# A change to a kernel

A Trainium2 kernel in raw Bass. Each change is traced through the code before it is run; then its result is given, and at the end why.

## The inputs

From the reference program:

~~~python
kernel_name = 'mk_hybrid_d1_jaxref_r8_64bb93'
~~~

The reference program's inputs, by name, type and shape:

~~~text
L0_attn_a_x: float32 [8, 512, 128]
L0_attn_a_Wq: float32 [128, 128]
L0_attn_a_Wk: float32 [128, 128]
L0_attn_a_Wv: float32 [128, 128]
L0_attn_a_Wb: float32 [16, 128]
L0_attn_a_Wo: float32 [128, 128]
L0_attn_a_conv_q: float32 [128, 4]
L0_attn_a_conv_k: float32 [128, 4]
L0_attn_a_conv_v: float32 [128, 4]
L0_attn_a_o_norm_w: float32 [8]
L0_attn_b_Wq: float32 [128, 128]
L0_attn_b_Wk: float32 [128, 128]
L0_attn_b_Wv: float32 [128, 128]
L0_attn_b_Wo: float32 [128, 128]
L0_attn_b_bo: float32 [128]
L0_ffn_Wg: float32 [128, 8]
L0_ffn_W1: float32 [8, 128, 256]
L0_ffn_W2: float32 [8, 256, 128]
~~~

## The kernel

This version passes the check below. Parts that the changes do not touch are left out, as marked.

~~~python
from contextlib import ExitStack
import concourse.bass as bass
from concourse import mybir
F32 = mybir.dt.float32
F32R = mybir.dt.float32r
I32 = mybir.dt.int32
ALU = mybir.AluOpType
ACT = mybir.ActivationFunctionType
AX_X = mybir.AxisListType.X
B, L, D = 8, 512, 128
H, HD = 16, 8
KC = 4
# ... lines 13 to 20 left out
O_GROUPS = ((0, 6), (6, 12), (12, NB))
# ... lines 22 to 26 left out
GROUPS = ((6,), (7, 8), (9, 10), (11, 12), (13, 14))
SPARSE = [r for group in GROUPS for r in group]
DENSE = [r for r in range(2 * NCH) if r not in SPARSE]
GROUP_OF = {r: g for g, group in enumerate(GROUPS) for r in group}
TILE = 128
ROOM = [NT * len(group) + TILE for group in GROUPS]
TILES = [2 * NT * len(group) // TILE + E for group in GROUPS]
FIRST_TILE = [sum(TILES[:g]) for g in range(len(GROUPS) + 1)]
# ... lines 35 to 40 stand in the diff
    return not isinstance(count, int) or count > 0
def held(eng, count):
    return count if isinstance(count, int) else eng.snap(eng.to_reg(count))
def bc(ap, axis, n):
    ap = ap.unsqueeze(axis)
# ... lines 46 to 48 left out
def build(nc, d, out):
    with ExitStack() as ctx:
# ... lines 51 to 54 left out
        ident = sb("ident", [128, 128])
        ones_block = sb("ones_block", [128, 128])
# ... lines 57 to 59 left out
        wqkv = sb("wqkv", [128, 3, D])
        wtap_h = sb("wtap_h", [128, 3 * KC + 1, D], F32R)
        wtap_l = sb("wtap_l", [128, 3 * KC + 1, D], F32R)
# ... lines 63 to 87 left out
        xnT_h = sb("xnT_h", [128, B, KC - 1 + CH], F32R)
        xnT_l = sb("xnT_l", [128, B, KC - 1 + CH], F32R)
# ... lines 90 to 105 left out
        wtap = prod_mem[:, 0:(3 * KC + 1) * D].rearrange("p (k f) -> p k f", f=D)
# ... lines 107 to 111 left out
        group_size = max(end - first for first, end in O_GROUPS)
# ... lines 113 to 148 left out
        x_b = sb("x_b", [128, J, D])
# ... lines 150 to 174 left out
        before = sb("before", [128, 128])
        every = sb("every", [128, 128])
# ... lines 177 to 179 left out
        expert_at = sb("expert_at", [128, len(GROUPS), E])
        expert_part = sb("expert_part", [128, len(GROUPS), E])
# ... lines 182 to 186 left out
        SLOTS = max(map(len, GROUPS))
        def slot(r):
            return GROUPS[GROUP_OF[r]].index(r)
        weight_mem = wqkv[:].rearrange("p k d -> p (k d)")
# ... lines 191 to 200 left out
        sizes = [("sel_shift", SLOTS * 2 * J * E), ("row_shift", SLOTS * 2 * J), ("past", E * STEPS), ("starts", E * E),
                 ("started", MOST_TILES * E), ("tile_row", MOST_TILES), ("tile_table", len(GROUPS) * MOST_TILES * 2),
                 ("pad_at", len(GROUPS) * E), ("tiles", 2 * E), ("first", MOST_TILES), ("expert", MOST_TILES),
                 ("offset", MOST_TILES), ("counts", E), ("shift", E)]
        low_at = {name: sum(size for _, size in sizes[:k]) for k, (name, _) in enumerate(sizes)}
# ... lines 206 to 212 left out
        tile_table = low["tile_table"][0:1].bitcast(I32).rearrange("p (g k c) -> p g k c", g=len(GROUPS), c=2)
        tiles, starting, shift = low["tiles"][:, 0:E], low["tiles"][:, E:2 * E], low["shift"]
        pad_at = low["pad_at"][0:1].bitcast(I32).rearrange("p (g k) -> p g k", g=len(GROUPS))
        BUFFERS = 6
        ROWS_WHY = "a tile starts inside its expert's room, and a pad starts at an expert's count, which is less than the room by a tile"
# ... lines 218 to 232 left out
        bank = ctx.enter_context(nc.psum_tensor("bank", [128, 8, 512], F32))
        TB, QB, KB, MB, XB, ZB, YB = 0, 1, 2, 3, 4, 5, 7
        staged_at = [[bank[:, at, HD * CH // 2 * part:HD * CH // 2 * (part + 1)] for at in (TB, YB)] for part in range(2)]
# ... lines 236 to 243 left out
        s_xs = [nc.dram_tensor(f"s_xs{g}", [E * ROOM[g], D], F32, kind="Internal").ap() for g in range(len(GROUPS))]
        s_ys = [nc.dram_tensor(f"s_ys{g}", [TILE * TILES[g], D], F32, kind="Internal").ap()
                for g in range(len(GROUPS))]
        go, w_loaded = sem("go"), sem("w_loaded")
        pool_ready = sem("pool_ready")
# ... lines 249 to 253 left out
        xnT_rest, taps_scaled, prep_loaded = sem("xnT_rest"), sem("taps_scaled"), sem("prep_loaded")
        taps_high, taps_low, w1_split = sem("taps_high"), sem("taps_low"), sem("w1_split")
        taps_loaded = [sem(f"taps_loaded_{z}") for z in "kvq"]
        k_squared, k_norms, k_norm_max = sem("k_squared"), sem("k_norms"), sem("k_norm_max")
        k_norm_log, k_norm_ready = sem("k_norm_log"), sem("k_norm_ready")
        projected, sig_exp, sig_log = sem("projected"), sem("sig_exp"), sem("sig_log")
        sig_ready, beta_exp, beta_log = sem("sig_ready"), sem("beta_exp"), sem("beta_log")
        beta_ready, silu_ready = sem("beta_ready"), sem("silu_ready")
        squared, norms, norm_max = sem("squared"), sem("norms"), sem("norm_max")
        norm_log, norm_ready, qk_ready = sem("norm_log"), sem("norm_ready"), sem("qk_ready")
# ... lines 264 to 282 left out
        xb_loaded, qk_projected, phi_low = sem("xb_loaded"), sem("qk_projected"), sem("phi_low")
# ... lines 284 to 295 left out
        scattered = [sem(f"scattered_{k}") for k in range(2)]
        gathered = [sem(f"gathered_{k}") for k in range(2)]
        tile_loaded = [sem(f"tile_loaded_{k}") for k in range(BUFFERS)]
        tile_stored = [sem(f"tile_stored_{k}") for k in range(len(ys))]
        tile_turned, tile_xT, tile_z = sem("tile_turned"), sem("tile_xT"), sem("tile_z")
        tile_hid, tile_y, tile_out = sem("tile_hid"), sem("tile_y"), sem("tile_out")
        TAPS = [slice(KC, 2 * KC), slice(2 * KC, 3 * KC + 1), slice(0, KC)]
        FIRST_BANKS = [dict(k=KB, v=ZB, beta=XB, q=QB), dict(k=MB, v=ZB + 1, beta=XB, q=ZB)]
        WEIGHTS = [(w1, d["w1"]), (wo_a[:], d["wo_a"]), (onorm[:], d["onorm"]), (wg[:], d["wg"]),
# ... lines 305 to 318 stand in the diff
        count_at = bank[:, MB, 4 * J * E:4 * J * E + E]
        def numer_bank(c, j):
            return TB if j % 2 == 0 else MB if c else XB
        def dense_route(n):
# ... lines 323 to 331 left out
        def _(sp):
            def load_x(c):
                taken = held(sp, J * c)
                sp.wait_ge(go, 1)
                if due(taken):
                    sp.wait_ge(xn_ready, taken)
                sp.dma_start(x_in[:].rearrange("p j d -> p (j d)"), d["x"][c]).then_inc(x_loaded, 16)
            def first_x(c):
                sp.wait_ge(xn_ready, J)
                sp.dma_start(x_in[:].rearrange("p j d -> p (j d)"), d["x"][c]).then_inc(x_loaded, 16)
# ... lines 342 to 352 stand in the diff
                store_qkv(c, 2, v_stored)
            def beta_out(c):
                sp.wait_ge(beta_ready, c + 1)
                sp.dma_start(s_beta[c].rearrange("b h t -> h b t"),
                             beta_T[:].rearrange("h (b t) -> h b t", b=B)).then_inc(beta_stored, 16)
            def k_in(c):
                sp.wait_ge(k_stored, 16 * (c + 1))
                if c:
                    sp.wait_ge(staged, 6 * c)
                    sp.wait_ge(qk_products, 2 * c)
                sp.dma_start(pin[:, 0].rearrange("p d t -> p (d t)"),
                             s_qkv[c, 1].rearrange("b (h d) t -> (b h) (d t)", h=H)).then_inc(k_loaded, 16)
            def v_in(c):
                sp.wait_ge(v_stored, 16 * (c + 1))
                if c:
                    sp.wait_ge(pre, PRE_OPS * (c - 1) + BS + 1)
                sp.dma_start(pin[:, 1].rearrange("p d t -> p (d t)"),
                             s_qkv[c, 2].rearrange("b (h d) t -> (b h) (d t)", h=H)).then_inc(v_loaded, 16)
            def beta_in(c):
                sp.wait_ge(beta_stored, 16 * (c + 1))
                if c:
                    sp.wait_ge(pre, PRE_OPS * (c - 1) + BS + 1)
                sp.dma_start(beta_p[:], s_beta[c].rearrange("b h t -> (b h) t")).then_inc(beta_loaded, 16)
# ... lines 376 to 413 left out
            def load_mid(c):
# ... lines 415 to 422 left out
                    sp.wait_ge(mid_stored, 16 * (NCH - N1))
                sp.dma_start(x_b[:].rearrange("p j d -> p (j d)"), s_x[c]).then_inc(xb_loaded, 16)
            def store_out(n, half):
                part = slice(J // 2 * half, J // 2 * (half + 1))
# ... lines 427 to 458 stand in the diff
                k_in(i + 1)
                if i >= 3:
                    store_mid(i - 3)
                if i:
# ... lines 463 to 466 left out
                if prep:
                    v_out(i + 2)
                    beta_out(i + 2)
                    v_in(i + 2)
                    beta_in(i + 2)
                    k_out(i + 2)
                    q_out(i + 2)
                if far:
                    load_x(i + 4)
# ... lines 476 to 483 left out
            def pads(g):
                sp.wait_ge(tabled, TABLE_OPS * g + 17)
                _, starts_at = nc.values_load_multi_w_load_instructions(
# ... lines 487 to 490 left out
            def tile_load(p):
                g = sum(2 * p >= first for first in FIRST_TILE[1:])
                k = 2 * p - FIRST_TILE[g]
                sp.wait_ge(tabled, TABLE_OPS * g + 17)
                if k == 0:
                    for par in range(2):
                        mine = [r for r in GROUPS[g] if r % 2 == par]
# ... lines 498 to 500 left out
                _, at = nc.values_load_multi_w_load_instructions(
                    tile_table[0:1, g, k:k + 2, 0], engines=[mybir.EngineType.SP], min_val=0, max_val=E * ROOM[g] - TILE,
                    skip_runtime_bounds_check_because=ROWS_WHY)
                _, e = nc.values_load_multi_w_load_instructions(
# ... lines 505 to 519 left out
            def tile_store(p):
                g = sum(2 * p >= first for first in FIRST_TILE[1:])
                first = TILE * (2 * p - FIRST_TILE[g])
                sp.wait_ge(tile_out, p + 1)
                sp.dma_start(s_ys[g][first:first + 2 * TILE].rearrange("(h p) d -> p h d", h=2),
                             ys[p % len(ys)].rearrange("p (h d) -> p h d", h=2)).then_inc(tile_stored[p % len(ys)], 16)
            def store_sparse(r):
                sp.wait_ge(combined, 2 * (SPARSE.index(r) + 1))
# ... lines 528 to 666 left out
            store_out(6, 1)
            sp.wait_ge(x2_stored, 16 * N1)
            sp.wait_ge(last_stored, 2 * 16 * (len(DENSE) - N1))
            sp.wait_ge(out_stored, 16 * len([r for r in SPARSE if r >= NCH]))
# ... lines 671 to 676 stand in the diff
            nc.gpsimd.memset(eps_on[:], DELTA_EPS).then_inc(pool_ready, 1)
            nc.gpsimd.memset(eps_l2[:], DELTA_EPS ** 2).then_inc(pool_ready, 1)
# ... lines 679 to 690 stand in the diff
            nc.gpsimd.iota(tile_number[:], [[1, MOST_TILES]], 0, 0, allow_small_or_imprecise_dtypes=True).then_inc(pool_ready, 1)
            for g in range(len(GROUPS)):
# ... lines 693 to 699 stand in the diff
            keys, values = wv[:, 0:HD], wv[:, HD:2 * HD]
            by_step = wv[:].rearrange("p f (n j) -> p f j n", j=BS)
            k_step = pin[:, 0].rearrange("p d (n j) -> p d j n", j=BS)
            q_step = q_p[:].rearrange("p d (n j) -> p d j n", j=BS)
# ... lines 704 to 735 left out
            def delta_outputs(c, g):
                first, end = O_GROUPS[g]
                n, at = slice(first, end), GROUP_OPS * (NG * c + g)
                oq = oq_mem[:, oq_size * (g % 2):oq_size * (g % 2) + (end - first) * BS * HD * (HD + 1)].rearrange(
                    "p (n j m d) -> p n j m d", j=BS, m=HD, d=HD + 1)
                later = later_u[:, :, 0:end - first]
# ... lines 742 to 750 left out
                for j in range(BS):
                    s_at = hist[:, first + (j > 0):end + (j > 0), :, :, BS]
# ... lines 753 to 797 left out
            def lin_keep(c):
                pool.wait_ge(xb_loaded, 16 * (c + 2))
                if c:
                    pool.wait_ge(x3_ready, c)
                tt(x_keep[:], x_b[:], bc(bo_rows[:], 1, J), ALU.add).then_inc(kept, 1)
            def scatter(r):
                k, g = SPARSE.index(r), GROUP_OF[r]
# ... lines 805 to 812 left out
            def gather(r):
                k, g = SPARSE.index(r), GROUP_OF[r]
# ... lines 815 to 817 left out
                pool.wait_ge(tabled, TABLE_OPS * (g + 1))
# ... lines 819 to 852 left out
        def _(act):
# ... lines 854 to 873 left out
            def xn_centre(c):
                act.wait_ge(x_loaded, 16 * c)
                act.wait_ge(xn_transposed, c)
                norm_centre(x_in, xn, neg_mean, c - 2, mean_ready, xn_centred)
# ... lines 878 to 881 left out
            def prep_xn(c):
                xn_centre(c)
                xn_rstd(c)
                xn_scale(c)
            def first_lin_centre():
                act.wait_ge(xb_loaded, 16 * 2)
                act.wait_ge(xn_transposed, NCH)
                norm_centre(x_b, xn, neg_mean, NCH - 2, mean_ready, xn_centred)
# ... lines 890 to 903 left out
            def delta_stage(c, late):
# ... lines 905 to 907 left out
                else:
                    act.wait_ge(pre, PRE_OPS * (c + 1))
                    act.wait_ge(taps_low, len(TAPS))
# ... lines 911 to 919 left out
            def prep_xnT(c, first=False, tb=KB):
                act.wait_ge(xn_transposed, c + 1)
                if due(4 * c):
                    act.wait_ge(projected, 4 * c)
                if not first:
                    for x in (xnT_h, xnT_l):
                        nc.scalar.copy(x[:, :, 0:KC - 1], x[:, :, CH:CH + KC - 1]).then_inc(halo_kept, 1)
                    act.wait_ge(halo_kept, 2 * c)
                nc.scalar.copy(xnT_h[:, :, KC - 1:], bank[:, tb, :].rearrange("p (b t) -> p b t", b=B)
                               ).then_inc(xnT_ready, 1)
            def prep_sigmoid(c, z):
                src = bank[:, (QB, KB, QB)[z], :]
                act.wait_ge(projected, 4 * c + z + 1)
                nc.scalar.activation(sig[:, z], src, ACT.Exp, scale=-1.0).then_inc(sig_exp, 1)
                act.wait_ge(sig_exp, 3 * c + z + 1)
                nc.scalar.activation(sig[:, z], sig[:, z], ACT.Ln, bias=one_col[:]).then_inc(sig_log, 1)
                act.wait_ge(sig_log, 3 * c + z + 1)
                nc.scalar.activation(sig[:, z], sig[:, z], ACT.Exp, scale=-1.0).then_inc(sig_ready, 1)
            def prep_beta(c):
                act.wait_ge(projected, 4 * c + 4)
# ... lines 940 to 946 left out
            def prep_square(c):
                act.wait_ge(silu_ready, 3 * c + 2)
# ... lines 949 to 959 left out
            def out_norm(c):
                act.wait_ge(o_norms, c + 1)
                nc.scalar.activation(orn[:], bank[:, MB, :], ACT.Ln, bias=eps_on[:], scale=1.0 / HD).then_inc(o_log, 1)
                act.wait_ge(o_log, c + 1)
                nc.scalar.activation(bank[:, MB, :], orn[:], ACT.Exp, scale=-0.5).then_inc(o_rnorm, 1)
# ... lines 965 to 969 left out
            def moe_xfT(n):
# ... lines 971 to 973 left out
                nc.scalar.copy(xfT[:], bank[:, MB, :]).then_inc(xfT_ready, 1)
# ... lines 975 to 1011 left out
            def moe_scale(n, e, wide=True, first=False):
# ... lines 1013 to 1015 left out
                if e % 2 == 0:
                    if due(EV * n + e // 2):
                        act.wait_ge(added, EV * n + e // 2)
                    if first:
# ... lines 1020 to 1035 left out
            def step1(i, prep=True, out=True, moe=True, tail=True, ahead=True, far=True, dense=True):
# ... lines 1037 to 1046 left out
                if prep:
                    prep_xnT(c)
                if moe:
                    moe_expert(n, 2)
                if far:
                    xn_centre(c + 1)
# ... lines 1053 to 1123 left out
            def lin_ktok(c, half):
# ... lines 1125 to 1129 left out
                nc.scalar.copy(k_tok[:, 4 * half:4 * half + 4], bank[:, (YB, TB)[half], :].rearrange(
                    "p (b f) -> p b f", b=4)).then_inc(ktok_ready, 1)
            def lin_outT(c):
# ... lines 1133 to 1135 left out
                nc.scalar.copy(linT, bank[:, MB, :]).then_inc(linT_ready, 1)
# ... lines 1137 to 1155 left out
                nc.scalar.activation(rstd[:], mv[:, :, 1], ACT.Ln, bias=eps_ln[:]).then_inc(rstd_log, 1)
                act.wait_ge(rstd_log, c + 1)
                nc.scalar.activation(rstd[:], rstd[:], ACT.Exp, scale=-0.5).then_inc(rstd_ready, 1)
            def taps_round(g):
                act.wait_ge(taps_scaled, g + 1)
# ... lines 1161 to 1167 stand in the diff
                act.wait_ge(sig_exp, 3 * c + r + 1)
                nc.scalar.activation(sig[:, z], sig[:, z], ACT.Ln, bias=one_col[:]).then_inc(sig_log, 1)
# ... lines 1170 to 1182 stand in the diff
                act.wait_ge(silu_ready, 3 * c + (3, 1)[z])
                nc.scalar.activation(sig[:, z], qkv[:, z], ACT.Square).then_inc((squared, k_squared)[z], 1)
            def first_norm(c, z):
                at = bank[:, FIRST_BANKS[c]["qk"[z]], :]
                act.wait_ge((norms, k_norms)[z], c + 1)
                nc.scalar.activation(rqk[:, z], at, ACT.Relu, bias=neg_l2[:]).then_inc((norm_max, k_norm_max)[z], 1)
                act.wait_ge((norm_max, k_norm_max)[z], c + 1)
                nc.scalar.activation(rqk[:, z], rqk[:, z], ACT.Ln, bias=eps_l2[:]).then_inc((norm_log, k_norm_log)[z], 1)
                act.wait_ge((norm_log, k_norm_log)[z], c + 1)
                nc.scalar.activation(at, rqk[:, z], ACT.Exp, scale=-0.5).then_inc((norm_ready, k_norm_ready)[z], 1)
            def w1_round():
                act.wait_ge(w_loaded, 16 * len(WEIGHTS))
                nc.scalar.copy(w1_h[:], w1).then_inc(w1_split, 1)
            nc.scalar.preload_act_table_set("natural_log_exp_and_others")
            act.wait_ge(go, 1)
            act.wait_ge(pool_ready, POOL_ALL)
            first_rstd(0)
            taps_round(0)
            prep_xnT(0, first=True, tb=TB)
            first_rstd(1)
# ... lines 1203 to 1225 stand in the diff
            xn_scale(2)
            step1(0, out=False, moe=False)
            step1(1, moe=False)
            step1(2, tail=False)
# ... lines 1230 to 1511 left out
        def _(pe):
            def prep_transpose(c, tb=KB):
# ... lines 1514 to 1516 left out
                if tb == KB:
                    pe.wait_ge(qk_ready, 2 * c)
                for j in range(J):
                    last = nc.tensor.transpose(bank[:, tb, 128 * j:128 * j + 128], xn[:, j], ident[:])
# ... lines 1521 to 1527 left out
            def prep_project(c, z):
# ... lines 1529 to 1531 left out
                if z < 2:
                    if due(c):
                        pe.wait_ge(qk_ready, 2 * c)
                else:
                    pe.wait_ge(silu_ready, 3 * c + 1)
                split_matmul(bank[:, (QB, KB, QB)[z], :],
                             [(KC * z + k, slice(k, k + CH)) for k in range(KC)]).then_inc(projected, 1)
            def prep_beta(c):
                pe.wait_ge(silu_ready, 3 * c + 2)
                split_matmul(bank[:, KB, :], [(3 * KC, slice(KC - 1, KC - 1 + CH))]).then_inc(projected, 1)
            def prep_norms(c):
                pe.wait_ge(squared, c + 1)
                pe.wait_ge(silu_ready, 3 * c + 3)
                pe.wait_ge(beta_exp, c + 1)
                for z in range(2):
                    last = nc.tensor.matmul(bank[:, QB + z, :], ones_block[:], sq[:, z], start=True, stop=True)
                last.then_inc(norms, 1)
            def out_norms(c):
# ... lines 1550 to 1556 left out
                nc.tensor.matmul(bank[:, MB, :], ones_block[:], osq[:], start=True, stop=True).then_inc(o_norms, 1)
            def out_project(c):
                pe.wait_ge(on_ready, c + 1)
                for j in range(J):
                    last = nc.tensor.matmul(bank[:, MB, 128 * j:128 * j + 128], on[:, 128 * j:128 * j + 128], wo_n[:],
                                            start=True, stop=True)
                last.then_inc(o_projected, 1)
            def moe_transpose(n):
                pe.wait_ge(xf_ready, J * (n + 1))
                for j in range(J):
                    last = nc.tensor.transpose(bank[:, MB, 128 * j:128 * j + 128], (xf_at[n % 2] if isinstance(n, int) and n >= SPARSE[0] else xf)[:, j], ident[:])
                last.then_inc(xf_transposed, 1)
            def moe_route(n, split=False):
# ... lines 1570 to 1572 left out
                for j in range(J):
                    for q in range(2):
                        last = nc.tensor.matmul(bank[64 * q:64 * q + 64, MB, E * j:E * j + E],
# ... lines 1576 to 1589 left out
            def moe_down(n, e, wide=True, first=False):
                pe.wait_ge(hid_ready, FC * (E * n + e + 1))
                if e % 2 == 0 and wide and not first:
# ... lines 1593 to 1598 left out
                elif first:
# ... lines 1600 to 1608 left out
            def moe_expert(n, e, wide=True, first=False):
                moe_up(n, e)
                if e >= 1:
                    moe_down(n, e - 1, wide, first and e <= 2)
            def lin_turn(c):
# ... lines 1614 to 1616 left out
                else:
                    pe.wait_ge(qk_ready, 2 * NCH)
                for j in range(J):
                    last = nc.tensor.transpose(bank[:, YB if c else KB, 128 * j:128 * j + 128], xn[:, j], ident[:])
                last.then_inc(xn_transposed, 1)
            def lin_project(c):
# ... lines 1623 to 1625 left out
                else:
                    pe.wait_ge(qk_ready, 2 * NCH)
# ... lines 1628 to 1673 left out
                    prep_norms(c)
                if moe:
                    moe_down(n, 7, wide=False)
            def first_project(c, name):
# ... lines 1678 to 1685 stand in the diff
                    pe.wait_ge(silu_ready, 2)
                terms = [(3 * KC, slice(KC - 1, KC - 1 + CH))] if name == "beta" else [
# ... lines 1688 to 1711 stand in the diff
            step1(0, out=False, moe=False)
            step1(1, moe=False)
            step1(2)
            with pe.Fori(3, NCH - 2) as i:
# ... lines 1716 to 1727 left out
            def lin_ktok(c, half):
# ... lines 1729 to 1735 left out
                for q in range(4):
                    last = nc.tensor.transpose(bank[:, (YB, TB)[half], 128 * q:128 * q + 128],
                                               phi_k[:, 4 * half + q].rearrange("p r t -> p (r t)"), ident[:])
# ... lines 1739 to 1756 left out
            def routed_away(n):
                pe.wait_ge(gate_ready, n)
                pe.wait_ge(rows_ready, len([r for r in SPARSE if r < n]))
                full = len([group for group in GROUPS if group[-1] < n])
                if full:
                    pe.wait_ge(tabled, TABLE_OPS * (full - 1) + 2)
# ... lines 1763 to 1787 left out
            def lin_state(c, k):
# ... lines 1789 to 1792 left out
                for b in range(4 * k, 4 * k + 4):
                    at = HALF_STATE * (b % 4)
                    for r in range(2):
                        rows = slice(64 * r, 64 * r + 64)
                        last = nc.tensor.matmul(bank[rows, TB, at:at + HALF_STATE], k_tok[:, b, rows],
# ... lines 1798 to 1800 left out
            def lin_transpose(c):
# ... lines 1802 to 1804 left out
                for j in range(J):
                    last = nc.tensor.transpose(bank[:, MB, 128 * j:128 * j + 128], lin[:, j], ident[:])
                last.then_inc(lin_transposed, 1)
            def lin_project_out(c):
                pe.wait_ge(linT_ready, c + 1)
                for j in range(J):
                    o = bank[:, MB, 128 * j:128 * j + 128]
                    last = nc.tensor.matmul(o, linT[:, 128 * j:128 * j + 128], wo_b[:], start=True, stop=True)
                last.then_inc(lin_projected, 1)
            def place(r):
                k, g = SPARSE.index(r), GROUP_OF[r]
                pe.wait_ge(selected, SELECT_OPS * (k + 1))
                pe.wait_ge(pool_ready, POOL_ALL + CONSTS)
# ... lines 1818 to 1820 left out
                for h in halves:
                    last = nc.tensor.matmul(place_at[h], every[:, h], ahead[:, slot(r), 0:J], start=False, stop=True,
                                            skip_group_check=True)
                if r == GROUPS[g][-1]:
                    for h in halves:
                        last = nc.tensor.matmul(count_at[h], every[:, h], ahead[:, slot(r), J], start=True, stop=True,
# ... lines 1827 to 1829 left out
            def tile_turn(p):
# ... lines 1831 to 1835 left out
                for h in range(2):
                    last = nc.tensor.transpose(bank[:, ZB + p % 2, TILE * h:TILE * (h + 1)], xs[2 * (p % BUFFERS) + h], ident[:])
                last.then_inc(tile_turned, 1)
            def tile_up(p):
# ... lines 1840 to 1847 left out
                g = sum(2 * p >= first for first in FIRST_TILE[1:])
                k = 2 * p - FIRST_TILE[g]
                pe.wait_ge(tabled, TABLE_OPS * g + 17)
                _, experts[p] = nc.values_load_multi_w_load_instructions(
# ... lines 1852 to 1866 left out
            def warm(k):
                pe.wait_ge(hid_ready, FC * E * N1)
                for _ in range(WARM[k]):
# ... lines 1870 to 2241 left out
        def _(dve):
# ... lines 2243 to 2254 left out
            def prep_xnT_rest(c, tb=KB):
                dve.wait_ge(xnT_ready, c + 1)
                tt(xnT_l[:, :, KC - 1:], bank[:, tb, :].rearrange("p (b t) -> p b t", b=B),
                   xnT_h[:, :, KC - 1:].bitcast(F32), ALU.subtract).then_inc(xnT_rest, 1)
            def prep_silu(c, z):
                dve.wait_ge(sig_ready, 3 * c + z + 1)
                if due(16 * c):
                    dve.wait_ge((q_stored, k_stored, v_stored)[z], 16 * c)
                tt(qkv[:, z], bank[:, (QB, KB, QB)[z], :], sig[:, z], ALU.mult).then_inc(silu_ready, 1)
            def prep_qk(c):
                dve.wait_ge(norm_ready, c + 1)
                tt(qkv[:, 1], qkv[:, 1], bank[:, KB, :], ALU.mult).then_inc(qk_ready, 1)
                stt(qkv[:, 0], qkv[:, 0], QSCALE, bank[:, QB, :], ALU.mult, ALU.mult).then_inc(qk_ready, 1)
            def delta_take(c, first=False):
                if first:
# ... lines 2270 to 2275 left out
            def delta_products(c, n, first=False):
                for g, (begin, _) in enumerate(O_GROUPS):
                    if g and n == begin - 1 and not first:
# ... lines 2279 to 2300 left out
            def delta_kdot(c):
                dve.wait_ge(pre, PRE_OPS * c + BS)
                red(kdot[:], kk[:].rearrange("p d k n -> p k n d"), AX_X, ALU.add).then_inc(kdot_ready, 1)
# ... lines 2304 to 2308 left out
            def delta_sum(c, g):
                first, end = O_GROUPS[g]
# ... lines 2311 to 2315 left out
                red(o_p[:, :, BS * first:BS * end].rearrange("p m t -> p t m"),
                    oq_mem[:, oq_size * (g % 2):oq_size * (g % 2) + (end - first) * BS * HD * (HD + 1)].rearrange(
                        "p (t m d) -> p t m d", m=HD, d=HD + 1)[:, :, :, HD // 2:], AX_X, ALU.add).then_inc(o_summed, 1)
            def out_on(c):
                dve.wait_ge(o_rnorm, c + 1)
                tt(on[:], o_T[:], bank[:, MB, :], ALU.mult).then_inc(on_ready, 1)
            def out_residual(c, x_r=x_r):
                dve.wait_ge(o_projected, c + 1)
                dve.wait_ge(xr_loaded, 16 * (c + 1))
                tt(x_r[:], x_r[:], bank[:, MB, :].rearrange("p (j d) -> p j d", j=J), ALU.add).then_inc(xr_ready, 1)
# ... lines 2326 to 2332 left out
            def moe_logits(n):
                dve.wait_ge(routed, n + 1)
                lp = bank[:, MB, 0:J * E].rearrange("p (j e) -> p j e", j=J)
                nc.vector.tensor_copy(logit[:], lp).then_inc(route, 1)
                red(lmax[:], lp, AX_X, ALU.max).then_inc(route, 1)
            def moe_above(n):
                dve.wait_ge(route, ROUTE_OPS * n + 2)
                lp = bank[:, MB, 0:J * E].rearrange("p (j e) -> p j e", j=J)
                tt(above, bc(logit[:], 2, E), bc(lp, 3, E), ALU.is_gt).then_inc(route, 1)
                tt(lsub[:], lp, bc(lmax[:], 2, E), ALU.subtract).then_inc(lsub_ready, 1)
            def moe_ties(n):
                dve.wait_ge(route, ROUTE_OPS * n + 3)
                lp = bank[:, MB, 0:J * E].rearrange("p (j e) -> p j e", j=J)
# ... lines 2346 to 2350 left out
            def routing(close):
                at = [bank[:, MB, J * E * k:J * E * (k + 1)].rearrange("p (j e) -> p j e", j=J) for k in (1, 2)]
# ... lines 2353 to 2424 left out
            def first_stats(c, src):
                dve.wait_ge((x_loaded, xb_loaded)[c], 16)
# ... lines 2427 to 2433 left out
                for j in range(J):
                    normed(xn, src, mv, rstd, j, xn_ready)
            def taps_scale(g):
                z = (1, 2, 0)[g]
# ... lines 2438 to 2444 stand in the diff
                tt(wtap_l[:, TAPS[g]], wtap[:, TAPS[g]], wtap_h[:, TAPS[g]].bitcast(F32), ALU.subtract).then_inc(taps_low, 1)
            def first_silu(c, r):
                z, name = ((1, "k"), (2, "v"), (0, "q"))[r]
                dve.wait_ge(sig_ready, 3 * c + r + 1)
                if c:
                    dve.wait_ge((k_stored, v_stored, q_stored)[r], 16)
                tt(qkv[:, z], bank[:, FIRST_BANKS[c][name], :], sig[:, z], ALU.mult).then_inc(silu_ready, 1)
            def first_k(c):
                dve.wait_ge(k_norm_ready, c + 1)
                tt(qkv[:, 1], qkv[:, 1], bank[:, FIRST_BANKS[c]["k"], :], ALU.mult).then_inc(qk_ready, 1)
            def first_q(c):
                dve.wait_ge(norm_ready, c + 1)
                stt(qkv[:, 0], qkv[:, 0], QSCALE, bank[:, FIRST_BANKS[c]["q"], :], ALU.mult, ALU.mult).then_inc(qk_ready, 1)
# ... lines 2458 to 2465 left out
            def first_keys():
                dve.wait_ge(k_loaded, 16)
                dve.wait_ge(beta_loaded, 16)
                tt(wv[:, 0:HD], pin[:, 0], bc(beta_p[:], 1, HD), ALU.mult).then_inc(pre, 1)
                dve.wait_ge(pre, 1)
                for i in range(BS - 1):
                    tt(kk[:, :, FIRST[i]:FIRST[i + 1]], by_step[:, 0:HD, i + 1:], bc(k_step[:, :, i], 2, BS - 1 - i),
                       ALU.mult).then_inc(pre, 1)
                dve.wait_ge(v_loaded, 16)
                tt(wv[:, HD:2 * HD], pin[:, 1], bc(beta_p[:], 1, HD), ALU.mult).then_inc(pre, 1)
            def first_solve():
                base = 2 + BS - 1
                dve.wait_ge(kdot_ready, 1)
                for i in range(BS - 1):
                    part = wv_part[:, :, 0:BS - 1 - i]
                    dve.wait_ge(pre, base + 2 * i)
                    tt(part, bc(by_step[:, :, i], 2, BS - 1 - i), bc(kdot[:, FIRST[i]:FIRST[i + 1]], 1, 2 * HD), ALU.mult
                       ).then_inc(pre, 1)
                    dve.wait_ge(pre, base + 2 * i + 1)
                    tt(by_step[:, :, i + 1:], by_step[:, :, i + 1:], part, ALU.subtract).then_inc(pre, 1)
            dve.wait_ge(pool_ready, POOL_ALL)
            def between(i, blk, gap, prep, out, moe, ahead, dense):
# ... lines 2488 to 2492 left out
                elif at == (1, 3):
                    if prep:
                        prep_xnT_rest(c)
# ... lines 2496 to 2501 left out
                elif at == (5, 0):
                    if ahead:
                        delta_kdot(i + 1)
# ... lines 2505 to 2527 left out
                elif at == (13, 0):
                    if out and dense:
                        moe_split(o, bank[:, MB, :])
# ... lines 2531 to 2560 left out
            def step1(i, prep=True, out=True, moe=True, ahead=True, first=False, dense=True):
                delta_take(i, first)
                for blk in range(NB):
                    delta_products(i, blk, first)
                    between(i, blk, 0, prep, out, moe, ahead, dense)
                    delta_u(i, blk)
                    between(i, blk, 1, prep, out, moe, ahead, dense)
                    delta_outer(i, blk)
                    between(i, blk, 2, prep, out, moe, ahead, dense)
# ... lines 2570 to 2600 stand in the diff
            step1(2)
            with dve.Fori(3, NCH - 2) as i:
                step1(i)
            step1(NCH - 2, prep=False)
            step1(NCH - 1, prep=False, ahead=False, dense=False)
            def lin_pre(c):
                dve.wait_ge(xb_loaded, 16 * (c + 2))
                stats(x_b, bn6, mv, bn_done, mv_ready, c + 1)
            def lin_xn(c):
                dve.wait_ge(rstd_ready, NCH + c + 1)
                dve.wait_ge(xn_transposed, NCH + c)
                for j in range(J):
                    normed(xn, x_b, mv, rstd, j, xn_ready)
# ... lines 2614 to 2646 left out
            def lin_state(c, k):
                dve.wait_ge(state_parts, 2 * c + k + 1)
                for r in range(2):
                    rows = slice(64 * r, 64 * r + 64)
                    tt(dstate[rows, 4 * k:4 * k + 4].rearrange("p b h e -> p b (h e)"),
                       bank[rows, TB, 0:4 * HALF_STATE].rearrange("p (b f) -> p b f", b=4),
# ... lines 2653 to 2659 left out
            def lin_residual(c):
                dve.wait_ge(lin_projected, c + 1)
                dve.wait_ge(kept, c + 1)
                tt(x3_at[c], x_keep[:], bank[:, MB, :].rearrange("p (j d) -> p j d", j=J), ALU.add).then_inc(x3_ready, 1)
# ... lines 2664 to 2668 left out
            def select(n):
                k, ranks = SPARSE.index(n), routing(True)[0]
                done = SELECT_OPS * k
# ... lines 2672 to 2683 left out
            def rows(n):
                k = SPARSE.index(n)
                dve.wait_ge(positioned, k + 1)
                dve.wait_ge(selected, SELECT_OPS * k + 4)
# ... lines 2688 to 2692 left out
            def gates(n):
                k = SPARSE.index(n)
# ... lines 2695 to 2705 left out
            def table(g):
                one, many, base = slice(0, 1), TILES[g], TABLE_OPS * g
                steps = ROOM[g] // TILE - 1
                first, expert, offset = [low[name][one, 0:many] for name in ("first", "expert", "offset")]
                counts, number = low["counts"], tile_number[one, 0:many]
                dve.wait_ge(positioned, SPARSE.index(GROUPS[g][-1]) + 1)
# ... lines 2712 to 2731 left out
                red(first, started[:, 0:many], AX_X, ALU.max).then_inc(tabled, 1)
                dve.wait_ge(tabled, base + 13)
                tt(offset, number, first, ALU.subtract).then_inc(tabled, 1)
# ... lines 2735 to 2739 left out
            def back(g):
                k, count = SPARSE.index(GROUPS[g][0]), len(GROUPS[g])
                rows_of = slice(0, 2 * J * count)
                dve.wait_ge(tabled, TABLE_OPS * g + 17)
                dve.wait_ge(route_part, 4 * (k + count))
                tt(sel_shift[:, rows_of], sel[:, 0:count].rearrange("p c s j e -> p (c s j) e"),
                   bc(shift, 1, 2 * J * count), ALU.mult).then_inc(tabled, 1)
                dve.wait_ge(tabled, TABLE_OPS * g + 18)
                red(row_shift[:, rows_of], sel_shift[:, rows_of], AX_X, ALU.add).then_inc(tabled, 1)
                dve.wait_ge(tabled, TABLE_OPS * g + 19)
                tt(back_at[:, k:k + count].rearrange("p c s j -> p (c s j)"), row_sum[:, 0:count].rearrange("p c s j -> p (c s j)"),
                   row_shift[:, rows_of], ALU.add).then_inc(tabled, 1)
            def combine(n):
                k, x = SPARSE.index(n), rows_at[n]
# ... lines 2754 to 2955 left out
def kernel(**inputs):
# ... lines 2957 to 2967 left out
    arrays = {
        "x": rows(a("attn_a_x")),
        "wqkv": np.stack([a("attn_a_Wq").T, a("attn_a_Wk").T, a("attn_a_Wv").T], axis=1),
        "conv": np.broadcast_to(convs[None], (128, 3, KC, D)).reshape(128, 3 * KC, D),
        "wbeta": np.pad(a("attn_a_Wb").T, ((0, 0), (0, D - H))),
# ... lines 2973 to 2981 left out
        "ident": np.eye(128, dtype=f),
        "ones_block": (p[:, None] // HD == p[None] // HD).astype(f),
# ... lines 2984 to 2997 left out
~~~

## The check

Each version is built for the chip and then run in the instruction-level simulator with its race detector on. The run must end, and the outputs must be finite and agree with the reference within bounds. A version can fail by a data race, a semaphore race, a deadlock, NaN or inf, wrong values, a read of memory that it has not written, or a refusal by the build. The simulator fills memory that was never written with NaN and refuses most reads of bytes that still belong to an earlier tile.

## Change 1, to the kernel above

~~~diff
--- before.py
+++ after.py
@@ -35,6 +35,7 @@
 MOST_TILES = max(TILES)
 MIXES = E + 1
 WARM = (4, 14, 6, 3, 3, 3, 3)
+FIRST_WARM = (12, 6)
 LN_EPS, DELTA_EPS, LIN_EPS = 1e-5, 1e-6, 1e-5
 QSCALE = float(HD) ** -0.5
 def due(count):
@@ -305,14 +306,14 @@
                    (w2[:], d["w2"]), (causal[:], d["causal"]),
                    (state_mask[:], d["state_mask"]), (head_mask[:], d["head_mask"]), (wqk_b[:], d["wqk_b"]),
                    (wv_b[:], d["wv_b"]), (wo_b[:], d["wo_b"]), (bo_rows[:], d["bo_rows"])]
-        POOL_ALL = 10
+        POOL_ALL = 11
         HALF = CH // 2
         FIRST = [i * (BS - 1) - i * (i - 1) // 2 for i in range(BS)]
         PRE_OPS = 2 + (BS - 1) + 2 * (BS - 1)
         GROUP_OPS = BS + 4
         NG = len(O_GROUPS)
         ROUTE_OPS = 10
-        CONSTS, SELECT_OPS, TABLE_OPS = 6 + 2 * len(GROUPS), 8, 20
+        CONSTS, SELECT_OPS, TABLE_OPS = 5 + 2 * len(GROUPS), 8, 20
         PAIRS_OF = FIRST_TILE[-1] // 2
         logits_at = bank[:, MB, 0:J * E].rearrange("p (j e) -> p j e", j=J)
         place_at = bank[:, MB, 3 * J * E:4 * J * E].rearrange("p (j e) -> p j e", j=J)
@@ -342,11 +343,11 @@
             def store_qkv(c, z, stored):
                 sp.dma_start(s_qkv[c, z].rearrange("b p t -> p b t"),
                              qkv[:, z, :].rearrange("p (b t) -> p b t", b=B)).then_inc(stored, 16)
-            def q_out(c):
-                sp.wait_ge(qk_ready, 2 * (c + 1))
+            def q_out(c, first=False):
+                sp.wait_ge(qk_ready, 3 if first else 2 * (c + 1))
                 store_qkv(c, 0, q_stored)
-            def k_out(c):
-                sp.wait_ge(qk_ready, 2 * c + 1)
+            def k_out(c, first=False):
+                sp.wait_ge(qk_ready, 2 if first else 2 * c + 1)
                 store_qkv(c, 1, k_stored)
             def v_out(c, first=False):
                 sp.wait_ge(silu_ready, 3 * c + (2 if first else 3))
@@ -427,32 +428,32 @@
                 sp.wait_ge(mixed, MIXES * (n - N1) + E + half)
                 sp.dma_start(out[dense_route(n) - NCH][:, D * part.start:D * part.stop], x2[:, part].rearrange("p j d -> p (j d)")
                              ).then_inc(last_stored, 16)
+            load_x(0)
             sp.dma_start(wtap[:, KC:2 * KC], d["conv"][:, KC:2 * KC]).then_inc(taps_loaded[0], 16)
-            load_x(0)
+            sp.dma_start(wqkv[:], d["wqkv"]).then_inc(taps_loaded[0], 16)
+            sp.dma_start(ident[:], d["ident"]).then_inc(prep_loaded, 16)
+            sp.dma_start(wtap[:, 3 * KC], d["wbeta"]).then_inc(taps_loaded[1], 16)
+            sp.dma_start(wtap[:, 2 * KC:3 * KC], d["conv"][:, 2 * KC:3 * KC]).then_inc(taps_loaded[1], 16)
+            sp.dma_start(x_b[:].rearrange("p j d -> p (j d)"), d["x"][1]).then_inc(xb_loaded, 16)
+            sp.dma_start(ones_block[:], d["ones_block"]).then_inc(taps_loaded[2], 16)
             sp.dma_start(wtap[:, 0:KC], d["conv"][:, 0:KC]).then_inc(taps_loaded[2], 16)
-            sp.dma_start(x_b[:].rearrange("p j d -> p (j d)"), d["x"][1]).then_inc(xb_loaded, 16)
-            sp.dma_start(ident[:], d["ident"]).then_inc(prep_loaded, 16)
-            sp.dma_start(wqkv[:], d["wqkv"]).then_inc(taps_loaded[0], 16)
-            sp.dma_start(wtap[:, 2 * KC:3 * KC], d["conv"][:, 2 * KC:3 * KC]).then_inc(taps_loaded[1], 16)
-            sp.dma_start(wtap[:, 3 * KC], d["wbeta"]).then_inc(taps_loaded[1], 16)
-            sp.dma_start(ones_block[:], d["ones_block"]).then_inc(prep_loaded, 16)
             for dst, src in WEIGHTS:
                 sp.dma_start(dst, src).then_inc(w_loaded, 16)
+            first_x(2)
+            k_out(0)
+            beta_out(0)
+            k_in(0)
+            beta_in(0)
             v_out(0, first=True)
-            beta_out(0)
-            first_x(2)
             v_in(0)
-            beta_in(0)
-            k_out(0)
-            k_in(0)
-            q_out(0)
+            k_out(1, first=True)
+            q_out(0, first=True)
             q_in(0)
-            v_out(1, first=True)
             beta_out(1)
-            k_out(1)
+            beta_in(1)
+            v_out(1)
+            v_in(1)
             q_out(1)
-            v_in(1)
-            beta_in(1)
             load_x(3)
             for i in range(NCH - 1):
                 prep, far, o = i + 2 < NCH, i + 4 < NCH, i - 1
@@ -671,6 +672,7 @@
         @block.gpsimd
         def _(pool):
             nc.gpsimd.memset(one_col[:], 1.0).then_inc(go, 1)
+            nc.gpsimd.memset(every[:], 1.0).then_inc(pool_ready, 1)
             nc.gpsimd.memset(xnT_h[:, :, 0:KC - 1].bitcast(F32), 0.0).then_inc(pool_ready, 1)
             nc.gpsimd.memset(xnT_l[:, :, 0:KC - 1].bitcast(F32), 0.0).then_inc(pool_ready, 1)
             nc.gpsimd.memset(eps_ln[:], LN_EPS).then_inc(pool_ready, 1)
@@ -679,12 +681,11 @@
             nc.gpsimd.memset(neg_l2[:], -DELTA_EPS ** 2).then_inc(pool_ready, 1)
             nc.gpsimd.memset(state[:].rearrange("p b h e -> p (b h e)"), 0.0).then_inc(pool_ready, 1)
             nc.gpsimd.memset(v_bd[:].rearrange("p b n r e -> p (b n r e)"), 0.0).then_inc(pool_ready, 1)
-            pool.wait_ge(pool_ready, 8)
+            pool.wait_ge(pool_ready, 9)
             for par in range(2):
                 nc.gpsimd.memset(v_bd[64 * par:64 * par + 64, :, :, par, HD], 1.0).then_inc(pool_ready, 1)
             tt = nc.gpsimd.tensor_tensor
             pool.wait_ge(pool_ready, POOL_ALL)
-            nc.gpsimd.memset(every[:], 1.0).then_inc(pool_ready, 1)
             nc.gpsimd.memset(zeros[:], 0.0).then_inc(pool_ready, 1)
             nc.gpsimd.iota(tile_steps[:], [[TILE, max(ROOM) // TILE]], 0, 0, allow_small_or_imprecise_dtypes=True
                            ).then_inc(pool_ready, 1)
@@ -693,7 +694,7 @@
                 nc.gpsimd.iota(expert_at[:, g], [[ROOM[g], E]], 0, 0, allow_small_or_imprecise_dtypes=True).then_inc(pool_ready, 1)
                 nc.gpsimd.iota(expert_part[:, g], [[ROOM[g] // TILE, E]], 0, 0, allow_small_or_imprecise_dtypes=True
                                ).then_inc(pool_ready, 1)
-            pool.wait_ge(pool_ready, POOL_ALL + 1)
+            pool.wait_ge(pool_ready, POOL_ALL)
             nc.gpsimd.affine_select(lower[:], every[:, 0:E * E].rearrange("p (e k) -> p e k", e=E), [[1, E], [-1, E]],
                                     ALU.is_ge, 0.0, -1, 0).then_inc(pool_ready, 1)
             nc.gpsimd.affine_select(before[:], every[:], [[1, 128]], ALU.is_ge, 0.0, -1, -1).then_inc(pool_ready, 1)
@@ -1161,7 +1162,7 @@
                 nc.scalar.copy(wtap_h[:, TAPS[g]], wtap[:, TAPS[g]]).then_inc(taps_high, 1)
             def first_sigmoid(c, r):
                 z, name = ((1, "k"), (2, "v"), (0, "q"))[r]
-                act.wait_ge(projected, 4 * c + (1, 2, 4)[r])
+                act.wait_ge(projected, 4 * c + (1, 3, 4)[r])
                 if c:
                     act.wait_ge(*((k_norms, c), (silu_ready, 2), (norms, c))[r])
                 nc.scalar.activation(sig[:, z], bank[:, FIRST_BANKS[c][name], :], ACT.Exp, scale=-1.0).then_inc(sig_exp, 1)
@@ -1170,13 +1171,15 @@
                 act.wait_ge(sig_log, 3 * c + r + 1)
                 nc.scalar.activation(sig[:, z], sig[:, z], ACT.Exp, scale=-1.0).then_inc(sig_ready, 1)
             def first_beta(c):
-                act.wait_ge(projected, 4 * c + 3)
+                act.wait_ge(projected, 4 * c + 2)
                 if c:
                     act.wait_ge(beta_stored, 16)
                 nc.scalar.activation(beta_T[:], bank[0:H, FIRST_BANKS[c]["beta"], :], ACT.Exp, scale=-1.0
                                      ).then_inc(beta_exp, 1)
+            def first_beta_log(c):
                 act.wait_ge(beta_exp, c + 1)
                 nc.scalar.activation(beta_T[:], beta_T[:], ACT.Ln, bias=one_col[0:H]).then_inc(beta_log, 1)
+            def first_beta_end(c):
                 act.wait_ge(beta_log, c + 1)
                 nc.scalar.activation(beta_T[:], beta_T[:], ACT.Exp, scale=-1.0).then_inc(beta_ready, 1)
             def first_square(c, z):
@@ -1203,23 +1206,27 @@
             taps_round(1)
             taps_round(2)
             first_sigmoid(0, 0)
+            first_beta(0)
+            first_square(0, 1)
+            first_beta_log(0)
+            first_norm(0, 1)
+            first_beta_end(0)
+            prep_xnT(1, tb=TB)
             first_sigmoid(0, 1)
-            first_square(0, 1)
-            first_beta(0)
-            prep_xnT(1, tb=TB)
-            first_norm(0, 1)
             w1_round()
+            first_sigmoid(1, 0)
             first_sigmoid(0, 2)
-            first_sigmoid(1, 0)
+            first_square(1, 1)
+            xn_centre(2)
+            first_norm(1, 1)
             first_square(0, 0)
-            xn_centre(2)
+            first_beta(1)
+            first_beta_log(1)
             first_norm(0, 0)
+            first_beta_end(1)
             first_sigmoid(1, 1)
             first_sigmoid(1, 2)
             first_square(1, 0)
-            first_square(1, 1)
-            first_beta(1)
-            first_norm(1, 1)
             first_norm(1, 0)
             xn_rstd(2)
             delta_stage(0, False)
@@ -1678,8 +1685,8 @@
                 if name == "k":
                     pe.wait_ge(xnT_ready, c + 1)
                     pe.wait_ge(xnT_rest, c + 1)
-                if c == 0 and name != "beta":
-                    pe.wait_ge(taps_low, "kvq".index(name) + 1)
+                if c == 0:
+                    pe.wait_ge(taps_low, dict(k=1, beta=2, v=2, q=3)[name])
                 if c and name == "beta":
                     pe.wait_ge(beta_exp, c)
                 if c and name == "q":
@@ -1688,24 +1695,32 @@
                     (KC * "qkv".index(name) + k, slice(k, k + CH)) for k in range(KC)]
                 split_matmul(bank[:, FIRST_BANKS[c][name], :], terms).then_inc(projected, 1)
             def first_norms(c, z):
+                if c == 0:
+                    pe.wait_ge(taps_loaded[2], 16 * 2)
                 pe.wait_ge((squared, k_squared)[z], c + 1)
                 nc.tensor.matmul(bank[:, FIRST_BANKS[c]["qk"[z]], :], ones_block[:], sig[:, z], start=True, stop=True
                                  ).then_inc((norms, k_norms)[z], 1)
-            pe.wait_ge(prep_loaded, 16 * 2)
+            def first_warm(count):
+                for _ in range(count):
+                    nc.tensor.matmul(bank[:, MB, 0:128], every[:], every[:], start=True, stop=True)
+            pe.wait_ge(pool_ready, 1)
+            first_warm(FIRST_WARM[0])
+            pe.wait_ge(prep_loaded, 16)
             pe.wait_ge(pool_ready, POOL_ALL)
             prep_transpose(0, tb=TB)
+            first_warm(FIRST_WARM[1])
             first_project(0, "k")
+            first_project(0, "beta")
             first_project(0, "v")
-            first_project(0, "beta")
-            first_project(0, "q")
             prep_transpose(1, tb=TB)
             first_norms(0, 1)
+            first_project(0, "q")
             first_project(1, "k")
+            first_project(1, "beta")
             first_project(1, "v")
-            first_project(1, "beta")
+            first_norms(1, 1)
             first_norms(0, 0)
             first_project(1, "q")
-            first_norms(1, 1)
             first_norms(1, 0)
             pe.wait_ge(w_loaded, 16 * len(WEIGHTS))
             pe.wait_ge(w1_split, 3)
@@ -2438,7 +2453,7 @@
                 rows = slice(KC * z, KC * z + KC)
                 dve.wait_ge(taps_loaded[0], 16 * 2)
                 if g:
-                    dve.wait_ge(taps_loaded[g], 16 * (2, 1)[g - 1])
+                    dve.wait_ge(taps_loaded[g], 16 * 2)
                 tt(wtap[:, rows], bc(wqkv[:, z], 1, KC), wtap[:, rows], ALU.mult).then_inc(taps_scaled, 1)
             def taps_rest(g):
                 dve.wait_ge(taps_high, g + 1)
@@ -2570,31 +2585,31 @@
                     delta_state(i, blk)
                     between(i, blk, 3, prep, out, moe, ahead, dense)
             first_stats(0, x_in)
+            taps_scale(0)
             first_xn(0, x_in)
+            taps_rest(0)
+            taps_scale(1)
+            prep_xnT_rest(0, tb=TB)
+            taps_rest(1)
             first_stats(1, x_b)
-            taps_scale(0)
-            taps_rest(0)
-            prep_xnT_rest(0, tb=TB)
-            taps_scale(1)
-            taps_rest(1)
+            taps_scale(2)
             first_xn(1, x_b)
-            taps_scale(2)
+            taps_rest(2)
             first_silu(0, 0)
-            taps_rest(2)
+            first_k(0)
             prep_xnT_rest(1, tb=TB)
             first_silu(0, 1)
-            first_k(0)
-            first_silu(0, 2)
             w1_rest()
-            first_keys()
             out_weights()
             first_silu(1, 0)
+            first_silu(0, 2)
+            first_keys()
+            delta_kdot(0)
+            first_k(1)
+            first_solve()
             first_q(0)
             first_silu(1, 1)
-            delta_kdot(0)
             first_silu(1, 2)
-            first_solve()
-            first_k(1)
             first_q(1)
             step1(0, out=False, moe=False, first=True)
             step1(1, moe=False)
~~~

### Trace

1. Hunks in order.
 - Constants: new `FIRST_WARM = (12, 6)`.
 - `POOL_ALL` goes 10 to 11, and `CONSTS` goes from 6+10 to 5+10.
 - `q_out`/`k_out` gain `first`, with new thresholds on `qk_ready`.
 - The SP start-up DMAs are reordered. `ones_block` now counts on `taps_loaded[2]`, and the stores and loads of chunks 0 and 1 are reordered.
 - Pool: the memset of `every` moves to the front, and two waits change (8 to 9, and `POOL_ALL + 1` to `POOL_ALL`).
 - ACT: the `projected` thresholds change in `first_sigmoid` and `first_beta`. The beta steps are split into three functions, and the start-up order changes.
 - PE: `first_project` waits, `first_norms` wait, new `first_warm` into bank MB, new project and norm order.
 - DVE: `taps_scale` wait becomes 32 for both later groups, and the start-up order changes.

2. Pool counts. The increments in order are `every`, `xnT_h`, `xnT_l`, `eps_ln`, `eps_on`, `eps_l2`, `neg_l2`, `state`, `v_bd`, which is 9, and `pool.wait_ge(pool_ready, 9)` matches. Two more for the ones columns give 11 = `POOL_ALL`. The total with `CONSTS` stays 26. The `affine_select` reads of `every` follow a wait for 11, which includes its memset.

3. Warm matmuls. They read `every[:]` and write `bank[:, MB, 0:128]`. PE waits `pool_ready >= 1`, and the first increment belongs to the memset of `every`. The next printed user of MB is `first_project(1, "k")`, also on PE, where matmuls complete in program order according to the Trainium skill's TensorE page. Its group starts MB afresh after the warm matmuls. The operands are fp32 SBUF and the output is 128 columns of one bank, which is legal.

4. Loads. `taps_loaded[0]` receives conv k and `wqkv` (32). `taps_loaded[1]` receives wbeta and conv v (32). `taps_loaded[2]` receives `ones_block` and conv q (32). The DVE waits `16 * 2` match. `first_norms(0, ...)` waits 32 on group 2, so `ones_block` has landed. `prep_loaded` now counts only `ident`, and PE waits 16.

5. `projected`. The PE order is k0=1, beta0=2, v0=3, q0=4, k1=5, beta1=6, v1=7, q1=8. `first_sigmoid` waits 1, 3, 4 and 5, 7, 8. `first_beta` waits 2 and 6. All agree. `prep_xnT(1)` waits 4, after q0, so `xnT_h` is free then.

6. `qk_ready`. The DVE order is `first_k(0)`=1, `first_k(1)`=2, `first_q(0)`=3, `first_q(1)`=4. SP waits 1 for `k_out(0)`, 2 for `k_out(1, first=True)`, 3 for `q_out(0, first=True)` and 4 for `q_out(1)`. These match.

7. `silu_ready`. The DVE order is (0,0)=1, (0,1)=2, (1,0)=3, (0,2)=4, (1,1)=5, (1,2)=6. Could `first_square(0, 0)`, which waits 3, read q of chunk 0 before its value at 4? On ACT `first_square(1, 1)` comes earlier and waits `3 * 1 + 1 = 4`, so the queue has already seen 4. That threshold is covered by queue position only.

8. Early ACT against DVE. ACT runs `first_rstd(0)`, `taps_round(0)`, `prep_xnT(0)`, `first_rstd(1)`, `taps_round(1)`, `taps_round(2)`. DVE now runs `first_stats(0)`, `taps_scale(0)`, `first_xn(0)`, `taps_rest(0)`, `taps_scale(1)`, `prep_xnT_rest(0)`, `taps_rest(1)`, `first_stats(1)`. `taps_rest(1)` begins with `dve.wait_ge(taps_high, g + 1)`, that is 2. The second `taps_high` increment comes from `taps_round(1)`, which stands behind `first_rstd(1)` on ACT.

9. What does `first_rstd(1)` need? It computes `nc.scalar.activation(rstd[:], mv[:, :, 1], ACT.Ln, ...)`, using the variance that `first_stats(1)` produces. Its opening wait lies in left-out lines. If that wait asks for the second statistics, DVE waits at `taps_rest(1)` for `taps_round(1)`, and ACT waits in `first_rstd(1)` for `first_stats(1)`, which DVE has not reached. That is a cycle. Before the change, `first_stats(1, x_b)` preceded every `taps_rest`, so no cycle stood there. This rests on an unseen wait, so it is strongly suggested but not shown.

10. Sigmoid counters, all in printed lines. `first_sigmoid(c, r)` issues Exp with `.then_inc(sig_exp, 1)` and then `act.wait_ge(sig_exp, 3 * c + r + 1)`. The new ACT order is (0,0), (0,1), (1,0), (0,2), (1,1), (1,2).
 - (0,0): the count becomes 1, wait 1.
 - (0,1): the count becomes 2, wait 2.
 - (1,0): the count becomes 3, wait `3 * 1 + 0 + 1 = 4`.
 Who could supply the fourth? The printed increments of `sig_exp` are in `first_sigmoid` and `prep_sigmoid`, both ACT code. The next is the Exp of `first_sigmoid(0, 2)`, queued behind this wait on the same engine. ACT's queue is strict FIFO, so ACT blocks for ever. In the old order (0,2) came before (1,0), and the count was 4 at that wait.

11. Does another wait soften this? The wait on `sig_log` has the same form, and its count would also be 3 against 4. The diff rewrote neither formula. On DVE, `first_silu(1, 0)` waits `sig_ready >= 4`, which ACT would reach only after both sigmoids, so DVE stops there too. PE and SP then stop behind them.

12. Remaining places. `first_beta(1)` waits `beta_stored` 16, issued by SP early after `beta_ready` 1. `v_out(1)` waits `silu_ready` 6, which is right for the new order. Nothing printed there produces an earlier race or unwritten read.

13. Weighing. The pool, load, `projected` and `qk_ready` counts were adapted consistently. The `sig_exp` threshold for chunk 1, group 0 was not, and it blocks ACT on every schedule from printed lines alone. The probable cycle through `first_rstd(1)` and `taps_rest(1)` would be met even earlier and has the same kind. The forecast is a deadlock during start-up.

Verdict before the run: it deadlocks (chance of passing: 3 in 100).

### Result

The version deadlocked.

~~~text
DeadlockException: Deadlock detected!
simulate(): machine quiescent with 36 timeline(s) still parked — deadlock:
  core 0 I-11492: parked on SemWait { wait: SyncWait { sync_type: semaphore, id: 121, ant_name: Some("taps_high"), wait_mode: sem_ge_imm, wait_value: Some(2), wait_reg: None }, receive_overhead_ns: 7 }
  core 0 I-2664: parked on SemWait { wait: SyncWait { sync_type: semaphore, id: 150, ant_name: Some("q_loaded"), wait_mode: sem_ge_imm, wait_value: Some(16), wait_reg: None }, receive_overhead_ns: 8 }
  core 0 I-3590: parked on SemWait { wait: SyncWait { sync_type: semaphore, id: 105, ant_name: Some("mv_ready"), wait_mode: sem_ge_imm, wait_value: Some(8), wait_reg: None }, receive_overhead_ns: 4 }
  core 0 I-5929: parked on SemWait { wait: SyncWait { sync_type: semaphore, id: 122, ant_name: Some("taps_low"), wait_mode: sem_ge_imm, wait_value: Some(2), wait_reg: None }, receive_overhead_ns: 29 }
[cut]
~~~

## Trying a fix

Steps 8 and 9 found the reported cycle: DVE's `taps_rest(1)` waits `taps_high` 2, and ACT waits `mv_ready` 8 in `first_rstd(1)`. Swapping that call with `taps_round(1)` keeps the early taps. Steps 7, 10 and 11 name the stale start-up counts, also mended.

~~~diff
--- before.py
+++ after.py
@@ -1167,7 +1167,7 @@
                     act.wait_ge(*((k_norms, c), (silu_ready, 2), (norms, c))[r])
                 nc.scalar.activation(sig[:, z], bank[:, FIRST_BANKS[c][name], :], ACT.Exp, scale=-1.0).then_inc(sig_exp, 1)
-                act.wait_ge(sig_exp, 3 * c + r + 1)
+                act.wait_ge(sig_exp, ((1, 2, 4), (3, 5, 6))[c][r])
                 nc.scalar.activation(sig[:, z], sig[:, z], ACT.Ln, bias=one_col[:]).then_inc(sig_log, 1)
-                act.wait_ge(sig_log, 3 * c + r + 1)
+                act.wait_ge(sig_log, ((1, 2, 4), (3, 5, 6))[c][r])
                 nc.scalar.activation(sig[:, z], sig[:, z], ACT.Exp, scale=-1.0).then_inc(sig_ready, 1)
             def first_beta(c):
@@ -1184,5 +1184,5 @@
                 nc.scalar.activation(beta_T[:], beta_T[:], ACT.Exp, scale=-1.0).then_inc(beta_ready, 1)
             def first_square(c, z):
-                act.wait_ge(silu_ready, 3 * c + (3, 1)[z])
+                act.wait_ge(silu_ready, ((4, 1), (6, 3))[c][z])
                 nc.scalar.activation(sig[:, z], qkv[:, z], ACT.Square).then_inc((squared, k_squared)[z], 1)
             def first_norm(c, z):
@@ -1203,6 +1203,6 @@
             taps_round(0)
             prep_xnT(0, first=True, tb=TB)
+            taps_round(1)
             first_rstd(1)
-            taps_round(1)
             taps_round(2)
             first_sigmoid(0, 0)
@@ -2461,5 +2461,5 @@
             def first_silu(c, r):
                 z, name = ((1, "k"), (2, "v"), (0, "q"))[r]
-                dve.wait_ge(sig_ready, 3 * c + r + 1)
+                dve.wait_ge(sig_ready, ((1, 2, 4), (3, 5, 6))[c][r])
                 if c:
                     dve.wait_ge((k_stored, v_stored, q_stored)[r], 16)
~~~

`taps_round(1)` needs only `taps_scale(1)`, so DVE passes `taps_rest(1)` and reaches `first_stats(1)`, which frees `first_rstd(1)`. The sigmoid counts then follow ACT's order, with `first_sigmoid(1, 0)` third and `first_sigmoid(0, 2)` fourth, and the square counts follow DVE's order. The remaining risk is a left-out wait, on Pool or in `out_weights`, that still assumes the old start-up order. The printed start-up waits otherwise close, so a pass is likelier than not. Chance of passing: 80 in 100.

The patched version passed the check.

The run confirms that the version passes with all four hunks; no hunk was tested alone, and it was not run on a chip. The swap cures the cycle and keeps the early `taps_rest(1)`. "ACT waits `mv_ready` 8 in `first_rstd(1)`" guessed at a left-out line. Step 7's threshold of 3 was too low by count, and before this patch queue position covered it. `v_out(1)` still waits for 6 where 5 would do.

## Why change 1 failed

The rule is that an increment queued behind a wait on an in-order engine cannot come before that wait is met, so two such engines must not each hold back what the other waits for. It follows from the issue order in the code; the Trainium skill's TensorE page calls ACT and DVE strict FIFO, so a chip would very likely hang too (not run). Before the change, `first_stats(1, x_b)` preceded every `taps_rest`, which protected the same ACT order.

The sigmoid counts rest on a second rule: a count threshold must be no lower than the place of the needed increment in the issue order, unless another wait or an explicit drain covers it, and no higher than the count that can arrive while the waiter stands still. `3 * c + r + 1` gave that place only while chunk 0's three sigmoids all came before chunk 1's.

The trace in hindsight. Steps 8 and 9 decided it, though step 9 rested on the left-out wait of `first_rstd(1)` and step 13 ranked the cycle second. The parked `mv_ready` 8, with the passing swap, all but settles that doubt. Steps 10 and 11 are sound arithmetic, but the failing run did not reach that wait, and the patched version mended it together with the cycle, so no run tests it alone.

Step 12 is false in "`v_out(1)` waits `silu_ready` 6, which is right for the new order": v of chunk 1 is increment 5, and 6 is q. The wait is safe but one increment late.

Step 3's "starts MB afresh" rested on the left-out `split_matmul`.

To carry over. When start-up calls are reordered on two in-order engines, merge both orders and check, for each wait, that its supplier is not queued behind that wait itself, nor, directly or through other engines, behind a wait on something the waiter issues later. Also recount every threshold computed from indices, such as `3 * c + r + 1`, against the new issue order.
